# A change to a kernel

A Trainium2 kernel in Tile for eight cores. Each change is traced through the code before it is run; then its result is given, and at the end why.

## The inputs

From the reference program:

~~~python
kernel_name = 'mk_seq_postln_d1_jaxref_r4_318cc2'
_drawn_inputs = setup_float32
def setup_float32(seed: int=0):
    np.random.seed(seed)
    _w = jnp.asarray
    def _L0_attn_setup():
        import jax, jax.numpy as jnp
        import numpy as np
        key = jax.random.key(0)
        ks = jax.random.split(key, 5)
        B, S, D = (1, 1024, 512)
        H, Dh = (16, 128)
        scale = 1.0 / np.sqrt(D).astype(np.float32)
        return {'x': jax.random.normal(ks[0], (B, S, D), dtype=jnp.float32), 'W_K': jax.random.normal(ks[1], (H, Dh, D), dtype=jnp.float32) * scale, 'W_Q': jax.random.normal(ks[2], (H, Dh, D), dtype=jnp.float32) * scale, 'W_V': jax.random.normal(ks[3], (H, Dh, D), dtype=jnp.float32) * scale, 'W_O': jax.random.normal(ks[4], (D, H * Dh), dtype=jnp.float32) * scale}
    _L0_attn_in = _L0_attn_setup()
    def _L0_ffn_setup():
        import jax, jax.numpy as jnp
        import numpy as np
        B, T = (1, 128)
        DIM = 512
        MOE_INTER = 352
        N_EXPERTS = 64
        TOPK = 6
        N_SHARED = 2
        SHARED_INTER = N_SHARED * MOE_INTER
        CAPACITY = 128
        ROUTE_SCALE = 1.0
        key = jax.random.key(0)
        ks = jax.random.split(key, 8)
        def w(k, shape, fan_in):
            return jax.random.normal(k, shape, jnp.float32) * fan_in ** (-0.5)
        return {'x': jax.random.normal(ks[0], (B, T, DIM), jnp.float32), 'gate_w': w(ks[1], (N_EXPERTS, DIM), DIM), 'w1': w(ks[2], (N_EXPERTS, MOE_INTER, DIM), DIM), 'w2': w(ks[3], (N_EXPERTS, DIM, MOE_INTER), MOE_INTER), 'w3': w(ks[4], (N_EXPERTS, MOE_INTER, DIM), DIM), 'sw1': w(ks[5], (SHARED_INTER, DIM), DIM), 'sw2': w(ks[6], (DIM, SHARED_INTER), SHARED_INTER), 'sw3': w(ks[7], (SHARED_INTER, DIM), DIM)}
    _L0_ffn_in = _L0_ffn_setup()
    _d = {'L0_attn_x': _L0_attn_in['x'], 'L0_attn_W_K': _L0_attn_in['W_K'], 'L0_attn_W_Q': _L0_attn_in['W_Q'], 'L0_attn_W_V': _L0_attn_in['W_V'], 'L0_attn_W_O': _L0_attn_in['W_O'], 'L0_ffn_gate_w': _L0_ffn_in['gate_w'], 'L0_ffn_w1': _L0_ffn_in['w1'], 'L0_ffn_w2': _L0_ffn_in['w2'], 'L0_ffn_w3': _L0_ffn_in['w3'], 'L0_ffn_sw1': _L0_ffn_in['sw1'], 'L0_ffn_sw2': _L0_ffn_in['sw2'], 'L0_ffn_sw3': _L0_ffn_in['sw3']}
    _x0 = _d['L0_attn_x']
    _d['L0_attn_x'] = jax.random.normal(jax.random.fold_in(jax.random.key(0), 1), (1, 2048, 512), dtype=_x0.dtype)
    del _x0
    return _d
def setup_float32(seed=0):
    import zlib
    import numpy as np
    out = dict(_drawn_inputs(seed))
    spreads = {}
    factors = {}
    for name, (base, spread) in spreads.items():
        noise = np.random.default_rng([zlib.crc32(name.encode()), seed]).standard_normal(out[name].shape)
        drawn = base * np.exp(spread * noise) if base else spread * noise
        out[name] = jnp.asarray(drawn.astype(out[name].dtype))
    for name, factor in factors.items():
        out[name] = (out[name] * factor).astype(out[name].dtype)
    return out
def setup_inputs():
    return {k: jnp.asarray(v).astype(jnp.bfloat16) for k, v in setup_float32(0).items()}
~~~

## The kernel

This version passes the check below.

~~~python
import concourse.bass as bass
import concourse.tile as tile
from concourse import mybir
AX = ("core_a", "core_b", "hbm")
BF = mybir.dt.bfloat16
F32 = mybir.dt.float32
I32 = mybir.dt.int32
U32 = mybir.dt.uint32
ACT = mybir.ActivationFunctionType
OP = mybir.AluOpType
AXX = mybir.AxisListType.X
ET = mybir.EngineType
SAFE_LO, SAFE_HI = 1e-20, 1e30
RG = [list(range(8))]
def input_shard_spec():
    return {
        "L0_attn_W_K": (AX, None, None),
        "L0_attn_W_Q": (AX, None, None),
        "L0_attn_W_V": (AX, None, None),
        "L0_attn_W_O": (None, AX),
        "L0_ffn_w1": (AX, None, None),
        "L0_ffn_w2": (AX, None, None),
        "L0_ffn_w3": (AX, None, None),
        "L0_ffn_sw1": (AX, None),
        "L0_ffn_sw3": (AX, None),
        "L0_ffn_sw2": (None, AX),
    }
def kernel(tc, ins, outs):
    nc = tc.nc
    x = ins["L0_attn_x"]
    x = x[0, :, :]
    out = outs[0][0, :, :]
    WK, WQ, WV, WO = (ins["L0_attn_W_" + s] for s in "KQVO")
    GW, W1, W2, W3, SW1, SW2, SW3 = (
        ins["L0_ffn_" + s] for s in ("gate_w", "w1", "w2", "w3", "sw1", "sw2", "sw3")
    )
    pid = nc.partition_id()
    from contextlib import ExitStack
    with ExitStack() as st:
        cst = st.enter_context(tc.tile_pool(name="cst", bufs=1))
        ps_b = st.enter_context(tc.tile_pool(name="ps_b", bufs=4, space=bass.MemoryType.PSUM))
        ps_z = st.enter_context(tc.tile_pool(name="ps_z", bufs=4, space=bass.MemoryType.PSUM))
        dr = st.enter_context(tc.tile_pool(name="dr", bufs=1, space=bass.MemoryType.DRAM))
        wk = st.enter_context(tc.tile_pool(name="wk", bufs=1))
        wn = st.enter_context(tc.tile_pool(name="wn", bufs=3))
        pp = st.enter_context(tc.tile_pool(name="pp", bufs=4))
        ident = cst.tile([128, 128], BF, name="ident")
        nc.gpsimd.memset(ident[:], 1.0)
        nc.gpsimd.affine_select(out=ident[:], in_=ident[:], compare_op=OP.is_equal, fill=0.0, base=0,
                                pattern=[[-1, 128]], channel_multiplier=1)
        evac_n = [0]
        def evac(o, i):
            evac_n[0] += 1
            if evac_n[0] % 2:
                nc.vector.tensor_copy(o, i)
            else:
                nc.scalar.copy(o, i)
        wq_ns = []
        for j, W in enumerate((WQ, WK, WV)):
            wq_ns.append(wn.tile([128, 2, 512], BF, name="wq_n%d" % j, tag="a1"))
            (nc.scalar if j % 2 == 0 else nc.sync).dma_start(out=wq_ns[j][:], in_=W.rearrange("h p d -> p h d"))
        x_sbs = [cst.tile([128, 8, 512], BF, name="x_sb%d" % i, tag="big%d" % i) for i in range(2)]
        for j in range(8):
            (nc.scalar if j % 2 else nc.sync).dma_start(out=x_sbs[j // 4][:, 2 * (j % 4):2 * (j % 4) + 2, :],
                              in_=x[256 * j:256 * (j + 1), :].rearrange("(t p) d -> p t d", p=128))
        wo_n = wn.tile([128, 4, 256], BF, name="wo_n", tag="a3")
        nc.scalar.dma_start(out=wo_n[:], in_=WO.rearrange("(a p) f -> p a f", p=128))
        s1_n = wn.tile([88, 2, 512], BF, name="s1_n", tag="a3")
        nc.scalar.dma_start(out=s1_n[:, 0, :], in_=SW1[:, :])
        nc.scalar.dma_start(out=s1_n[:, 1, :], in_=SW3[:, :])
        s2_n = wn.tile([128, 4, 88], BF, name="s2_n", tag="a2")
        nc.scalar.dma_start(out=s2_n[:], in_=SW2.rearrange("(a p) f -> p a f", p=128))
        gw_n = wn.tile([64, 512], BF, name="gw_n", tag="a2")
        nc.scalar.dma_start(out=gw_n[:], in_=GW[:, :])
        x_own = cst.tile([128, 2, 512], BF, name="x_own", tag="x_own")
        for c in range(2):
            nc.sync.dma_start(out=x_own[:, c, :], in_=x[bass.ds(pid * 128 + c * 1024, 128), :])
        Xd = dr.tile([2048, 512], BF, name="Xd")
        Pd = dr.tile([2176, 512], BF, name="Pd")
        triu = cst.tile([128, 128], BF, name="triu")
        nc.gpsimd.memset(triu[:], 1.0)
        nc.gpsimd.affine_select(out=triu[:], in_=triu[:], compare_op=OP.is_ge, fill=0.0, base=0,
                                pattern=[[1, 128]], channel_multiplier=-1)
        mhalf = cst.tile([128, 1], F32, name="mhalf")
        nc.gpsimd.memset(mhalf[:], -0.5)
        onef = cst.tile([128, 1], F32, name="onef")
        nc.gpsimd.memset(onef[:], 1.0)
        ones = cst.tile([128, 128], BF, name="ones")
        nc.gpsimd.memset(ones[:], 1.0)
        io16 = cst.tile([128, 16], F32, name="io16")
        nc.gpsimd.iota(io16[:], pattern=[[1, 16]], base=0, channel_multiplier=0, allow_small_or_imprecise_dtypes=True)
        tok2 = cst.tile([128, 2], F32, name="tok2")
        nc.gpsimd.iota(tok2[:], pattern=[[1, 2]], base=0, channel_multiplier=2, allow_small_or_imprecise_dtypes=True)
        qpos = cst.tile([128, 16], F32, name="qpos")
        nc.gpsimd.iota(qpos[:], pattern=[[128, 16]], base=0, channel_multiplier=1, allow_small_or_imprecise_dtypes=True)
        t256 = cst.tile([128, 8, 64], BF, name="t256")
        nc.gpsimd.iota(t256[:], pattern=[[256, 8], [0, 64]], base=0, channel_multiplier=0, allow_small_or_imprecise_dtypes=True)
        dump = cst.tile([128, 1], F32, name="dump")
        nc.gpsimd.iota(dump[:], pattern=[[0, 1]], base=2048, channel_multiplier=1, allow_small_or_imprecise_dtypes=True)
        bd = cst.tile([128, 8, 8], F32, name="bd")
        nc.gpsimd.memset(bd[:], 1.0)
        nc.gpsimd.affine_select(out=bd[:], in_=bd[:], compare_op=OP.is_ge, fill=0.0, base=0,
                                pattern=[[-16, 8], [0, 8]], channel_multiplier=1)
        nc.gpsimd.affine_select(out=bd[:], in_=bd[:], compare_op=OP.is_ge, fill=0.0, base=15,
                                pattern=[[16, 8], [0, 8]], channel_multiplier=-1)
        hm = cst.tile([128, 16], F32, name="hm")
        nc.gpsimd.memset(hm[:], 0.0)
        for e in range(8):
            nc.gpsimd.affine_select(out=hm[:], in_=hm[:], compare_op=OP.not_equal, fill=1.0, base=-16 * e,
                                    pattern=[[-1, 16]], channel_multiplier=1)
        wT = cst.tile([128, 3, 4, 256], BF, name="wT")
        for j in range(3):
            t = ps_b.tile([128, 4, 256], BF, name="tr", tag="b")
            for h in range(2):
                for dk in range(4):
                    nc.tensor.transpose(t[:, dk, h * 128:(h + 1) * 128], wq_ns[j][:, h, dk * 128:(dk + 1) * 128], ident[:])
            evac(wT[:, j, :, :], t[:])
        xTs = [cst.tile([128, 4, 1024], BF, name="xT%d" % i, tag="big%d" % (2 + i)) for i in range(2)]
        def xpose(tt):
            t = ps_b.tile([128, 4, 256], BF, name="tr", tag="b")
            for a in range(2):
                for dk in range(4):
                    nc.tensor.transpose(t[:, dk, a * 128:(a + 1) * 128], x_sbs[tt // 4][:, 2 * (tt % 4) + a, dk * 128:(dk + 1) * 128], ident[:])
            evac(xTs[tt // 4][:, :, (tt % 4) * 256:(tt % 4 + 1) * 256], t[:])
        qT = cst.tile([128, 2, 2048], BF, name="qT", tag="big5")
        kT = cst.tile([128, 2, 2048], BF, name="kT", tag="big6")
        v1 = cst.tile([128, 16, 2, 129], BF, name="v1", tag="big7")
        nc.vector.memset(v1[:, :, :, 128:129], 1.0)
        def qkv(g):
            for j, dst in ((0, qT), (1, kT)):
                for h in range(2):
                    m = ps_b.tile([128, 512], F32, name="mm", tag="b")
                    for dk in range(4):
                        nc.tensor.matmul(m[:], lhsT=wT[:, j, dk, h * 128:(h + 1) * 128],
                                         rhs=xTs[g // 2][:, dk, (g % 2) * 512:(g % 2 + 1) * 512], start=dk == 0, stop=dk == 3)
                    evac(dst[:, h, g * 512:(g + 1) * 512], m[:])
            for tp in range(2):
                m = ps_b.tile([128, 2, 256], F32, name="mm", tag="b")
                for a in range(2):
                    t = g * 4 + tp * 2 + a
                    for dk in range(4):
                        nc.tensor.matmul(m[:, a, :], lhsT=xTs[t // 8][:, dk, (t % 8) * 128:(t % 8 + 1) * 128], rhs=wT[:, 2, dk, :],
                                         start=dk == 0, stop=dk == 3)
                t0 = g * 4 + tp * 2
                evac(v1[:, t0:t0 + 2, :, 0:128], m[:].rearrange("p a (h e) -> p a h e", h=2))
        SC = 1.0 / float(128.0) ** 0.5
        zTs = [cst.tile([128, 8, 2, 128], BF, name="zT%d" % c, tag="zT%d" % c) for c in range(2)]
        rsums = [cst.tile([128, 2, 8], F32, name="rsum%d" % c) for c in range(2)]
        flags = {}
        def guard_flag(c):
            ok = wk.tile([128, 2, 16], F32, name="ok")
            okc = wk.tile([128, 1], F32, name="okc")
            rs = rsums[c][:].rearrange("p h t -> p (h t)")
            nc.vector.tensor_scalar(ok[:, 0, :], rs, SAFE_LO, None, op0=OP.is_ge)
            nc.vector.scalar_tensor_tensor(ok[:, 1, :], rs, SAFE_HI, ok[:, 0, :], op0=OP.is_le, op1=OP.mult, accum_out=okc[:])
            m = ps_b.tile([128, 512], F32, name="mm", tag="b")
            nc.tensor.matmul(m[0:1, 0:1], lhsT=okc[:], rhs=onef[:], start=True, stop=True)
            flags[c] = cst.tile([1, 1], I32, name="cnt%d" % c)
            nc.vector.tensor_copy(flags[c][:], m[0:1, 0:1])
        def guard(c):
            v = nc.values_load(flags[c][:], min_val=0, max_val=2048)
            with tc.If(v < 2048):
                for h in range(2):
                    with tc.For_i(0, 8, 1) as qt:
                        safe_attn(c, h, qt)
        def safe_attn(c, h, qt):
            nch = 2 * c + 2
            mx = wk.tile([128, 4], F32, name="mx")
            nb = wk.tile([128, 1], F32, name="nb")
            thr = wk.tile([128, 1], F32, name="thr")
            nc.vector.tensor_copy(thr[:], qpos[:, bass.ds(qt + c * 8, 1)])
            rm = wk.tile([128, 2, 512], F32, name="rm", tag="zr")
            r, mk = rm[:, 0, :], rm[:, 1, :]
            def scores(j):
                s = ps_b.tile([128, 512], F32, name="s", tag="b")
                nc.tensor.matmul(s[:], lhsT=qT[:, h, bass.ds(qt * 128 + c * 1024, 128)], rhs=kT[:, h, j * 512:(j + 1) * 512],
                                 start=True, stop=True)
                nc.gpsimd.iota(mk, pattern=[[1, 512]], base=j * 512, channel_multiplier=0, allow_small_or_imprecise_dtypes=True)
                nc.vector.tensor_scalar(mk, mk, thr[:], -3e38, op0=OP.is_gt, op1=OP.mult)
                nc.vector.tensor_tensor(r, s[:], mk, op=OP.add)
            for j in range(nch):
                scores(j)
                nc.vector.tensor_reduce(mx[:, j:j + 1], r, axis=AXX, op=OP.max)
            nc.vector.tensor_reduce(nb[:], mx[:, 0:nch], axis=AXX, op=OP.max)
            z = ps_z.tile([128, 2, 256], F32, name="z", tag="z")
            for j in range(nch):
                scores(j)
                nc.vector.tensor_scalar(r, r, nb[:], None, op0=OP.subtract)
                P = pp.tile([128, 512], BF, name="P")
                nc.scalar.activation(P[:], r, ACT.Exp, scale=SC)
                t = ps_b.tile([128, 4, 128], BF, name="tr", tag="b")
                for a in range(4):
                    nc.tensor.transpose(t[:, a, :], P[:, a * 128:(a + 1) * 128], ident[:])
                PT = pp.tile([128, 512], BF, name="P")
                nc.vector.tensor_copy(PT[:], t[:].rearrange("p a q -> p (a q)"))
                for a in range(4):
                    k = 4 * j + a
                    nc.tensor.matmul(z[:, 0, 0:129], lhsT=PT[:, a * 128:(a + 1) * 128], rhs=v1[:, k, h, :],
                                     start=k == 0, stop=k == 4 * nch - 1)
            nc.vector.reciprocal(nb[:], z[:, 0, 128:129])
            zn = pp.tile([128, 512], BF, name="P")
            nc.vector.tensor_scalar(zn[:, 0:128], z[:, 0, 0:128], nb[:], None, op0=OP.mult)
            t = ps_b.tile([128, 4, 128], BF, name="tr", tag="b")
            nc.tensor.transpose(t[:, 0, :], zn[:, 0:128], ident[:])
            nc.vector.tensor_copy(zTs[c][:, bass.ds(qt, 1), h, :], t[:, 0:1, :])
        def attn(g, h):
            c = g // 2
            zz = [ps_z.tile([128, 2, 256], F32, name="z", tag="z") for _ in range(2)]
            kts = list(range(4 * g, 4 * g + 4)) + list(range(4 * g))
            for kt in kts:
                off = max(0, kt - 4 * g) * 128
                s = ps_b.tile([128, 512], F32, name="s", tag="b")
                nc.tensor.matmul(s[:, off:512], lhsT=kT[:, h, kt * 128:(kt + 1) * 128],
                                 rhs=qT[:, h, g * 512 + off:(g + 1) * 512], start=True, stop=True)
                P = pp.tile([128, 512], BF, name="P")
                nc.scalar.activation(P[:, off:512], s[:, off:512], ACT.Exp, scale=SC)
                if kt >= 4 * g:
                    nc.gpsimd.affine_select(out=P[:, off:off + 128], in_=P[:, off:off + 128], compare_op=OP.is_ge,
                                            fill=0.0, base=0, pattern=[[1, 128]], channel_multiplier=-1)
                for qt in range(off // 128, 4):
                    last = kts[-1] if g > 0 else 4 * g + qt
                    nc.tensor.matmul(zz[qt // 2][:, qt % 2, 0:129], lhsT=P[:, qt * 128:(qt + 1) * 128], rhs=v1[:, kt, h, :],
                                     start=kt == 4 * g and qt % 2 == 0, stop=kt == last, skip_group_check=True)
            zn = wk.tile([128, 4, 128], BF, name="zn", bufs=2)
            for i in range(2):
                rec = wk.tile([128, 2], F32, name="rec", bufs=2)
                rs = rsums[c][:, h, (g % 2) * 4 + 2 * i:(g % 2) * 4 + 2 * i + 2]
                nc.vector.tensor_copy(rs, zz[i][:, :, 128])
                nc.vector.reciprocal(rec[:], rs)
                nc.vector.tensor_tensor(zn[:, 2 * i:2 * i + 2, :], zz[i][:, :, 0:128],
                                        rec[:].unsqueeze(2).to_broadcast([128, 2, 128]), op=OP.mult)
            t = ps_b.tile([128, 4, 128], BF, name="tr", tag="b")
            for qt in range(4):
                nc.tensor.transpose(t[:, qt, :], zn[:, qt, :], ident[:])
            r0 = (g % 2) * 4
            nc.vector.tensor_copy(zTs[c][:, r0:r0 + 4, h, :], t[:])
        for tt in range(4):
            xpose(tt)
        for g in range(2):
            qkv(g)
        pk = cst.tile([128, 2240], BF, name="pk", tag="pk")
        nc.gpsimd.memset(pk[:, 1728:2240], 0.0)
        for a2 in range(1):
            t = ps_b.tile([128, 2, 512], BF, name="tr", tag="b")
            for h in range(2):
                for a in range(4):
                    nc.tensor.transpose(t[:, h, a * 128:(a + 1) * 128], wo_n[:, a, h * 128:(h + 1) * 128], ident[:])
            evac(pk[:, 0:1024].rearrange("p (h d) -> p h d", h=2), t[:])
            t = ps_b.tile([128, 2, 4, 88], BF, name="tr", tag="b")
            for w in range(2):
                for dk in range(4):
                    nc.tensor.transpose(t[:, w, dk, :], s1_n[:, w, dk * 128:(dk + 1) * 128], ident[0:88, 0:88])
            evac(pk[:, 1024:1728].rearrange("p (w k i) -> p w k i", w=2, k=4), t[:])
            t = ps_b.tile([128, 512], BF, name="tr", tag="b")
            for a in range(4):
                nc.tensor.transpose(t[0:88, a * 128:(a + 1) * 128], s2_n[:, a, :], ident[:])
            evac(pk[0:88, 1728:2240], t[0:88, :])
        wpk = cst.tile([128, 8, 2240], BF, name="wpk", tag="wpk")
        with tc.collective(replica_groups=RG, shared_outs=[wpk[:]], sems=1, stream="w") as cc:
            inc = cc.remote_dma_broadcast_einops(wpk[:], pk[:], remote_sem=cc.sems[0], repeat="R p f -> S p R f")
            cc.wait_inc(cc.sems[0], inc, acquire=[wpk[:]])
        gwT = cst.tile([128, 4, 64], BF, name="gwT")
        t = ps_b.tile([128, 4, 64], BF, name="tr", tag="b")
        for dk in range(4):
            nc.tensor.transpose(t[:, dk, :], gw_n[:, dk * 128:(dk + 1) * 128], ident[0:64, 0:64])
        evac(gwT[:], t[:])
        x1 = cst.tile([128, 2, 512], F32, name="x1", tag="pk")
        x1T = cst.tile([128, 4, 2, 128], BF, name="x1T")
        ABs = []
        Ms = []
        def layernorm(dst, src, tag):
            stt = wk.tile([128, 6], F32, name="st")
            nc.vector.bn_stats(stt[:], src)
            mv = wk.tile([128, 2], F32, name="mv")
            nc.vector.bn_aggr(mv[:], stt[:])
            rs = wk.tile([128, 1], F32, name="rs")
            nc.vector.tensor_scalar(rs[:], mv[:, 1:2], 1e-5, None, op0=OP.add)
            nc.gpsimd.tensor_tensor(rs[:], rs[:], mhalf[:], op=OP.pow)
            nc.vector.tensor_scalar(dst, src, mv[:, 0:1], rs[:], op0=OP.subtract, op1=OP.mult)
        zrs = {}
        def send_z(c):
            zr = zrs[c] = wk.tile([128, 8, 2, 128], BF, name="zr")
            with tc.collective(replica_groups=RG, shared_outs=[zr[:]], sems=1, stream="z%d" % c) as cc:
                inc = cc.remote_dma_broadcast_einops(
                    zr[:].rearrange("p r h t -> p r (h t)"), zTs[c][:].rearrange("p s h t -> p s (h t)"),
                    remote_sem=cc.sems[0], rearrange="R p S f -> S p R f")
                cc.wait_inc(cc.sems[0], inc, acquire=[zr[:]])
        xbs = {}
        def oproj(c):
            zr = zrs[c]
            m = ps_b.tile([128, 512], F32, name="mm", tag="b")
            for s in range(8):
                for h in range(2):
                    nc.tensor.matmul(m[:], lhsT=zr[:, s, h, :], rhs=wpk[:, s, h * 512:(h + 1) * 512],
                                     start=s == 0 and h == 0, stop=s == 7 and h == 1)
            r = wk.tile([128, 512], F32, name="res")
            nc.vector.tensor_tensor(r[:], m[:], x_own[:, c, :], op=OP.add)
            layernorm(x1[:, c, :], r[:], "a%d" % c)
            xb = xbs[c] = wk.tile([128, 512], BF, name="xb")
            nc.vector.tensor_copy(xb[:], x1[:, c, :])
            with tc.collective(replica_groups=RG, shared_outs=[Xd[:]], sems=1, stream="x%d" % c) as cc:
                inc = cc.remote_dma_broadcast_einops(
                    Xd[:].rearrange("(r p c) f -> p r c f", p=128, c=2)[:, :, c, :], xb[:],
                    remote_sem=cc.sems[0], repeat="R p f -> S p R f", exact_deps=True)
                cc.wait_inc(cc.sems[0], inc, acquire=[Xd[:]])
        Ges = {}
        def router(c):
            xb = xbs[c]
            t = ps_b.tile([128, 4, 128], BF, name="tr", tag="b")
            for dk in range(4):
                nc.tensor.transpose(t[:, dk, :], xb[:, dk * 128:(dk + 1) * 128], ident[:])
            nc.scalar.copy(x1T[:, :, c, :], t[:])
            m = ps_b.tile([128, 512], F32, name="mm", tag="b")
            for dk in range(4):
                nc.tensor.matmul(m[:, 0:64], lhsT=x1T[:, dk, c, :], rhs=gwT[:, dk, :], start=dk == 0, stop=dk == 3)
            lg = wk.tile([128, 64], F32, name="lg")
            nc.vector.tensor_copy(lg[:], m[:, 0:64])
            t8 = wk.tile([128, 8], F32, name="t8")
            nc.vector.max(t8[:], lg[:])
            nm = wk.tile([128, 1], F32, name="nm")
            nc.vector.tensor_scalar(nm[:], t8[:, 0:1], -1.0, None, op0=OP.mult)
            ex = wk.tile([128, 64], F32, name="ex")
            sm = wk.tile([128, 1], F32, name="sm")
            nc.scalar.activation(ex[:], lg[:], ACT.Exp, bias=nm[:], accum_out=sm[:])
            rc = wk.tile([128, 1], F32, name="rc")
            nc.vector.reciprocal(rc[:], sm[:])
            nc.vector.tensor_scalar(ex[:], ex[:], rc[:], 1e-30, op0=OP.mult, op1=OP.max)
            G = wk.tile([128, 64], BF, name="G")
            nc.vector.scalar_tensor_tensor(G[:], lg[:], t8[:, 5:6], ex[:], op0=OP.is_ge, op1=OP.mult)
            m = ps_b.tile([128, 512], BF, name="tr", tag="b")
            nc.tensor.transpose(m[0:64, 0:128], G[:], ident[:])
            GT = wk.tile([64, 128], BF, name="GT")
            nc.vector.tensor_copy(GT[:], m[0:64, 0:128])
            Ge = Ges[c] = wk.tile([8, 8, 128], BF, name="Ge")
            with tc.collective(replica_groups=RG, shared_outs=[Ge[:]], sems=1, stream="g%d" % c) as cc:
                inc = cc.remote_dma_broadcast_einops(Ge[:], GT[:], remote_sem=cc.sems[0],
                                                     rearrange="R (S e) t -> S e R t")
                cc.wait_inc(cc.sems[0], inc, acquire=[Ge[:]])
        def slots(c):
            Ge = Ges[c]
            m = ps_b.tile([128, 512], BF, name="tr", tag="b")
            for T in range(8):
                nc.tensor.transpose(m[:, T * 8:(T + 1) * 8], Ge[:, T, :], ident[0:8, 0:8])
            M = cst.tile([128, 64], BF, name="M%d" % c)
            nc.vector.tensor_scalar(M[:], m[:, 0:64], 0.0, None, op0=OP.is_gt)
            Gt = wk.tile([128, 64], F32, name="Gt")
            nc.scalar.copy(Gt[:], m[:, 0:64])
            Ms.append(M)
            m = ps_b.tile([128, 512], F32, name="mm", tag="b")
            first = True
            if c == 1:
                for T in range(8):
                    nc.tensor.matmul(m[:, 0:64], lhsT=ones[:], start=first, stop=False, skip_group_check=True,
                                     rhs=Ms[0][:, T * 8:(T + 1) * 8].unsqueeze(1).to_broadcast([128, 8, 8]))
                    first = False
            nc.tensor.matmul(m[:, 0:64], lhsT=triu[:], rhs=M[:], start=first, stop=False, skip_group_check=True)
            for T in range(7):
                k = 7 - T
                nc.tensor.matmul(m[:, (T + 1) * 8:64], lhsT=ones[:], start=False, stop=T == 6, skip_group_check=True,
                                 rhs=M[:, T * 8:(T + 1) * 8].unsqueeze(1).to_broadcast([128, k, 8]))
            pf = wk.tile([128, 64], F32, name="pf")
            nc.vector.tensor_scalar(pf[:], M[:], -4096.0, 4095.0, op0=OP.mult, op1=OP.add)
            pi = wk.tile([128, 64], I32, name="pi")
            nc.vector.tensor_tensor(pi[:], pf[:], m[:, 0:64], op=OP.add)
            hi = wk.tile([128, 64], I32, name="hi")
            lo = wk.tile([128, 64], I32, name="lo")
            nc.vector.tensor_scalar(lo[:], pi[:], 7, None, op0=OP.bitwise_and)
            nc.vector.tensor_scalar(hi[:], pi[:], 3, None, op0=OP.arith_shift_right)
            B = wk.tile([128, 8, 4, 64], BF, name="B%d" % c, bufs=1)
            B0 = B[:, :, 0, :].rearrange("p t (e l) -> p t e l", e=8)
            nc.vector.tensor_tensor(B0, lo[:].rearrange("p (t e) -> p t e", t=8).unsqueeze(3).to_broadcast([128, 8, 8, 8]),
                                    io16[:, 0:8].unsqueeze(1).unsqueeze(1).to_broadcast([128, 8, 8, 8]), op=OP.is_equal)
            A = wk.tile([128, 64, 16], BF, name="A%d" % c, bufs=1)
            nc.vector.tensor_tensor(A[:], hi[:].unsqueeze(2).to_broadcast([128, 64, 16]),
                                    io16[:].unsqueeze(1).to_broadcast([128, 64, 16]), op=OP.is_equal)
            nc.vector.tensor_scalar(B[:, :, 1, :], B[:, :, 0, :], tok2[:, c:c + 1], None, op0=OP.mult)
            nc.vector.tensor_tensor(B[:, :, 2, :], B[:, :, 0, :], t256[:], op=OP.mult)
            nc.vector.tensor_tensor(B[:, :, 3, :].rearrange("p t (e l) -> p t e l", e=8), B0,
                                    Gt[:].rearrange("p (t e) -> p t e", t=8).unsqueeze(3).to_broadcast([128, 8, 8, 8]), op=OP.mult)
            ABs.append((A, B))
        zero = wk.tile([128, 512], BF, name="xg", bufs=8)
        nc.gpsimd.memset(zero[:], 0.0)
        nc.sync.dma_start(out=Pd[:].rearrange("(a p) f -> p a f", p=128),
                          in_=zero[:].unsqueeze(1).to_broadcast([128, 17, 512]))
        w13T, w2T = {}, {}
        def wexp(e):
            a1 = wn.tile([128, 2, 2, 512], BF, name="a1")
            a3 = wn.tile([96, 2, 512], BF, name="a3")
            a2 = wn.tile([128, 4, 352], BF, name="a2")
            for w, W in enumerate((W1, W3)):
                nc.sync.dma_start(out=a1[:, w, :, :], in_=W[e, 0:256, :].rearrange("(a p) d -> p a d", p=128))
                nc.sync.dma_start(out=a3[:, w, :], in_=W[e, 256:352, :])
            nc.sync.dma_start(out=a2[:], in_=W2[e].rearrange("(a p) i -> p a i", p=128))
            tE = cst.tile([128, 4352], BF, name="wE%d" % e, tag="big%d" % e)
            t13 = tE[:, 0:2816].rearrange("p (w k i) -> p w k i", w=2, k=4)
            t2 = tE[:, 2816:4352].rearrange("p (c d) -> p c d", c=3)
            for w in range(2):
                t = ps_b.tile([128, 4, 256], BF, name="tr", tag="b")
                for a in range(2):
                    for dk in range(4):
                        nc.tensor.transpose(t[:, dk, a * 128:(a + 1) * 128], a1[:, w, a, dk * 128:(dk + 1) * 128], ident[:])
                evac(t13[:, w, :, 0:256], t[:])
            t = ps_b.tile([128, 2, 4, 96], BF, name="tr", tag="b")
            for w in range(2):
                for dk in range(4):
                    nc.tensor.transpose(t[:, w, dk, :], a3[:, w, dk * 128:(dk + 1) * 128], ident[0:96, 0:96])
            evac(t13[:, :, :, 256:352], t[:])
            t = ps_b.tile([128, 2, 512], BF, name="tr", tag="b")
            for ic in range(2):
                for a in range(4):
                    nc.tensor.transpose(t[:, ic, a * 128:(a + 1) * 128], a2[:, a, ic * 128:(ic + 1) * 128], ident[:])
            evac(t2[:, 0:2, :], t[:])
            t = ps_b.tile([128, 512], BF, name="tr", tag="b")
            for a in range(4):
                nc.tensor.transpose(t[0:96, a * 128:(a + 1) * 128], a2[:, a, 256:352], ident[:])
            evac(t2[0:96, 2, :], t[0:96, :])
            w13T[e] = t13
            w2T[e] = t2
        base = cst.tile([128, 2, 512], F32, name="base", tag="zT1")
        hs = cst.tile([88, 8, 256], BF, name="hs", tag="zT0")
        def shared_h(s):
            m1 = ps_b.tile([128, 512], F32, name="mm", tag="b")
            for w in range(2):
                for dk in range(4):
                    o = 1024 + w * 352 + dk * 88
                    nc.tensor.matmul(m1[0:88, w * 256:(w + 1) * 256], lhsT=wpk[:, s, o:o + 88],
                                     rhs=x1T[:, dk, :, :].rearrange("p c t -> p (c t)"), start=dk == 0, stop=dk == 3)
            sg = wk.tile([88, 256], F32, name="sg", bufs=2)
            nc.scalar.activation(sg[:], m1[0:88, 0:256], ACT.Silu)
            nc.vector.tensor_tensor(hs[:, s, :], sg[:], m1[0:88, 256:512], op=OP.mult)
        for h in range(2):
            for g in range(2):
                attn(g, h)
        guard_flag(0)
        for tt in range(4, 8):
            xpose(tt)
        qkv(2)
        guard(0)
        send_z(0)
        qkv(3)
        oproj(0)
        attn(2, 0)
        router(0)
        attn(2, 1)
        slots(0)
        attn(3, 0)
        attn(3, 1)
        guard_flag(1)
        guard(1)
        send_z(1)
        wexp(0)
        wexp(1)
        wexp(2)
        oproj(1)
        wexp(3)
        router(1)
        wexp(4)
        slots(1)
        for i in range(4):
            shared_h(i)
        m = ps_b.tile([128, 512], F32, name="mm", tag="b")
        n = 0
        for c in range(2):
            A, B = ABs[c]
            for T in range(8):
                nc.tensor.matmul(m[:, 0:256], lhsT=A[:, T * 8:(T + 1) * 8, :].rearrange("p e h -> p (e h)"),
                                 rhs=B[:, T, :, :].rearrange("p v l -> p (v l)"), start=n == 0, stop=n == 15)
                n += 1
        Dm = wk.tile([128, 4, 8, 8], F32, name="Dm", bufs=1)
        nc.vector.tensor_tensor(Dm[:], m[:, 0:256].rearrange("p (v e l) -> p v e l", v=4, e=8),
                                bd[:].unsqueeze(1).to_broadcast([128, 4, 8, 8]), op=OP.mult)
        D = wk.tile([128, 4, 8], F32, name="D", bufs=1)
        nc.vector.tensor_reduce(D[:], Dm[:].rearrange("p v e l -> p v l e"), axis=AXX, op=OP.add)
        L = wk.tile([128, 4, 16, 8], F32, name="L", bufs=1, tag="res")
        nc.vector.tensor_tensor(L[:], D[:].unsqueeze(2).to_broadcast([128, 4, 16, 8]),
                                hm[:].unsqueeze(1).unsqueeze(3).to_broadcast([128, 4, 16, 8]), op=OP.mult)
        m = ps_b.tile([128, 512], F32, name="mm", tag="b")
        for v in range(4):
            nc.tensor.matmul(m[:, v * 8:(v + 1) * 8], lhsT=L[:, v, :, :].rearrange("p h l -> p (h l)"),
                             rhs=bd[:, :, 0], start=True, stop=True)
        S = cst.tile([128, 4, 8], F32, name="S")
        nc.vector.tensor_copy(S[:].rearrange("p v e -> p (v e)"), m[:, 0:32])
        idf = wk.tile([128, 8], F32, name="idf")
        nc.vector.tensor_tensor(idf[:], S[:, 1, :], S[:, 2, :], op=OP.add)
        idg = cst.tile([128, 8], U32, name="idg")
        nc.vector.tensor_copy(idg[:], idf[:])
        nv = wk.tile([128, 8], F32, name="nv")
        nc.vector.tensor_scalar(nv[:], S[:, 0, :], -1.0, 1.0, op0=OP.mult, op1=OP.add)
        ids = cst.tile([128, 8], U32, name="ids")
        nc.vector.scalar_tensor_tensor(ids[:], nv[:], dump[:], idf[:], op0=OP.mult, op1=OP.add)
        xgs = []
        for e in range(8):
            xg = wk.tile([128, 512], BF, name="xg", bufs=8)
            nc.gpsimd.indirect_dma_start(out=xg[:], out_offset=None, in_=Xd[:],
                                         in_offset=bass.IndirectOffsetOnAxis(ap=idg[:, e:e + 1], axis=0))
            xgs.append(xg)
        for i in range(4, 8):
            shared_h(i)
        for c in range(2):
            m = ps_b.tile([128, 512], F32, name="mm", tag="b")
            for s in range(8):
                nc.tensor.matmul(m[:], lhsT=hs[:, s, c * 128:(c + 1) * 128], rhs=wpk[0:88, s, 1728:2240],
                                 start=s == 0, stop=s == 7)
            nc.vector.tensor_tensor(base[:, c, :], m[:], x1[:, c, :], op=OP.add)
        for e in range(5, 8):
            wexp(e)
        for e in range(8):
            xg = xgs[e]
            t = ps_b.tile([128, 4, 128], BF, name="tr", tag="b")
            for dk in range(4):
                nc.tensor.transpose(t[:, dk, :], xg[:, dk * 128:(dk + 1) * 128], ident[:])
            xe = wk.tile([128, 4, 128], BF, name="xe", bufs=2)
            nc.vector.tensor_copy(xe[:], t[:])
            h1 = ps_b.tile([128, 3, 128], F32, name="s", tag="b")
            h3 = ps_b.tile([128, 3, 128], F32, name="s", tag="b")
            for w, hh in enumerate((h1, h3)):
                for ic in range(3):
                    n = 128 if ic < 2 else 96
                    for dk in range(4):
                        nc.tensor.matmul(hh[0:n, ic, :], lhsT=w13T[e][:, w, dk, ic * 128:ic * 128 + n], rhs=xe[:, dk, :],
                                         start=dk == 0, stop=dk == 3)
            sg = wk.tile([128, 3, 128], F32, name="sge", bufs=2)
            hT = wk.tile([128, 3, 128], BF, name="hT", bufs=2)
            for (a, b, n) in ((0, 2, 128), (2, 3, 96)):
                nc.scalar.activation(sg[0:n, a:b, :], h1[0:n, a:b, :], ACT.Silu)
                nc.vector.tensor_tensor(hT[0:n, a:b, :], sg[0:n, a:b, :], h3[0:n, a:b, :], op=OP.mult)
            m = ps_b.tile([128, 512], F32, name="mm", tag="b")
            for ic in range(3):
                n = 128 if ic < 2 else 96
                nc.tensor.matmul(m[:], lhsT=hT[0:n, ic, :], rhs=w2T[e][0:n, ic, :], start=ic == 0, stop=ic == 2)
            y = wk.tile([128, 512], BF, name="y", bufs=3)
            nc.scalar.mul(y[:], m[:], S[:, 3, e:e + 1])
            nc.gpsimd.indirect_dma_start(out=Pd[:], out_offset=bass.IndirectOffsetOnAxis(ap=ids[:, e:e + 1], axis=0),
                                         in_=y[:], in_offset=None, compute_op=OP.add)
        pro = cst.tile([128, 9, 1024], BF, name="pro", tag="wpk")
        pr = pro[:, 8, :]
        with tc.collective(replica_groups=RG, shared_outs=[pr], shared_ins=[Pd[0:2048, :]], sems=1, stream="p") as cc:
            inc = cc.remote_dma_broadcast_einops(
                pr, Pd[0:2048, :].rearrange("(s p c) f -> (s p) (c f)", p=128, c=2),
                remote_sem=cc.sems[0], reduce="R (S p) f -> S p f", op=OP.add)
            cc.wait_inc(cc.sems[0], inc, acquire=[pr], acquire_for_writing=[Pd[0:2048, :]])
        ob = cst.tile([128, 1024], BF, name="ob", tag="x_own")
        for c in range(2):
            r = wk.tile([128, 512], F32, name="res")
            nc.vector.tensor_tensor(r[:], pr[:, c * 512:(c + 1) * 512], base[:, c, :], op=OP.add)
            layernorm(ob[:, c * 512:(c + 1) * 512], r[:], "f%d" % c)
        oe = pro[:, 0:8, :]
        with tc.collective(replica_groups=RG, shared_outs=[oe], sems=1, stream="o") as cc:
            inc = cc.remote_dma_broadcast_einops(oe, ob[:], remote_sem=cc.sems[0], repeat="R p f -> S p R f")
            cc.wait_inc(cc.sems[0], inc, acquire=[oe])
        for c in range(2):
            nc.sync.dma_start(out=out[c * 1024:(c + 1) * 1024, :].rearrange("(r p) f -> p r f", p=128),
                              in_=oe[:, :, c * 512:(c + 1) * 512])
~~~

## The check

Each version is built for the chip and then run in the instruction-level simulator with its race detector on. The run must end, and the outputs must be finite and agree with the reference within bounds. A version can fail by a data race, a semaphore race, a deadlock, NaN or inf, wrong values, a read of memory that it has not written, or a refusal by the build. The simulator fills memory that was never written with NaN and refuses most reads of bytes that still belong to an earlier tile. Tile gives a tile its slot at its first write; tiles of one tag take their slots in the order in which the code first writes them, while other ready work may be reordered; a deadlock over slots is found when the kernel is built.

## Change 1, to the kernel above

~~~diff
--- before.py
+++ after.py
@@ -1,6 +1,8 @@
 import concourse.bass as bass
 import concourse.tile as tile
 from concourse import mybir
+from concourse.kernels.custom_comms.operand import get_peer_info
+from concourse.libnrt import ArmIdentity, PhysicalAddress, logical_to_physical_core_id
 AX = ("core_a", "core_b", "hbm")
 BF = mybir.dt.bfloat16
 F32 = mybir.dt.float32
@@ -25,6 +27,17 @@
         "L0_ffn_sw3": (AX, None),
         "L0_ffn_sw2": (None, AX),
     }
+def root_routes():
+    routes, incs = {}, {}
+    for k in range(128):
+        arm = ArmIdentity(k, n=128)
+        rank = arm.logical % 8
+        root = logical_to_physical_core_id(arm.logical - rank)
+        peer = get_peer_info(arm.pa, PhysicalAddress.from_phys(root))
+        routes[k] = (rank, peer)
+        if rank:
+            incs[root] = incs.get(root, 0) + bin(peer.peer_dma_mask).count("1")
+    return routes, incs
 def kernel(tc, ins, outs):
     nc = tc.nc
     x = ins["L0_attn_x"]
@@ -35,6 +48,7 @@
         ins["L0_ffn_" + s] for s in ("gate_w", "w1", "w2", "w3", "sw1", "sw2", "sw3")
     )
     pid = nc.partition_id()
+    send_to, incs = root_routes()
     from contextlib import ExitStack
     with ExitStack() as st:
         cst = st.enter_context(tc.tile_pool(name="cst", bufs=1))
@@ -502,52 +516,84 @@
                 nc.tensor.matmul(m[:], lhsT=hs[:, s, c * 128:(c + 1) * 128], rhs=wpk[0:88, s, 1728:2240],
                                  start=s == 0, stop=s == 7)
             nc.vector.tensor_tensor(base[:, c, :], m[:], x1[:, c, :], op=OP.add)
-        for e in range(5, 8):
-            wexp(e)
-        for e in range(8):
-            xg = xgs[e]
+        xes, hhs = {}, {}
+        def exp_in(e):
             t = ps_b.tile([128, 4, 128], BF, name="tr", tag="b")
             for dk in range(4):
-                nc.tensor.transpose(t[:, dk, :], xg[:, dk * 128:(dk + 1) * 128], ident[:])
-            xe = wk.tile([128, 4, 128], BF, name="xe", bufs=2)
-            nc.vector.tensor_copy(xe[:], t[:])
-            h1 = ps_b.tile([128, 3, 128], F32, name="s", tag="b")
-            h3 = ps_b.tile([128, 3, 128], F32, name="s", tag="b")
-            for w, hh in enumerate((h1, h3)):
+                nc.tensor.transpose(t[:, dk, :], xgs[e][:, dk * 128:(dk + 1) * 128], ident[:])
+            xes[e] = wk.tile([128, 4, 128], BF, name="xe", bufs=3)
+            nc.vector.tensor_copy(xes[e][:], t[:])
+        def exp_up(e):
+            hh = [ps_z.tile([128, 3, 128], F32, name="hh", tag="z") for _ in range(2)]
+            for w in range(2):
                 for ic in range(3):
                     n = 128 if ic < 2 else 96
                     for dk in range(4):
-                        nc.tensor.matmul(hh[0:n, ic, :], lhsT=w13T[e][:, w, dk, ic * 128:ic * 128 + n], rhs=xe[:, dk, :],
+                        nc.tensor.matmul(hh[w][0:n, ic, :], lhsT=w13T[e][:, w, dk, ic * 128:ic * 128 + n], rhs=xes[e][:, dk, :],
                                          start=dk == 0, stop=dk == 3)
             sg = wk.tile([128, 3, 128], F32, name="sge", bufs=2)
             hT = wk.tile([128, 3, 128], BF, name="hT", bufs=2)
             for (a, b, n) in ((0, 2, 128), (2, 3, 96)):
-                nc.scalar.activation(sg[0:n, a:b, :], h1[0:n, a:b, :], ACT.Silu)
-                nc.vector.tensor_tensor(hT[0:n, a:b, :], sg[0:n, a:b, :], h3[0:n, a:b, :], op=OP.mult)
+                nc.scalar.activation(sg[0:n, a:b, :], hh[0][0:n, a:b, :], ACT.Silu)
+                nc.vector.tensor_tensor(hT[0:n, a:b, :], sg[0:n, a:b, :], hh[1][0:n, a:b, :], op=OP.mult)
+            hhs[e] = hT
+        def exp_down(e):
             m = ps_b.tile([128, 512], F32, name="mm", tag="b")
             for ic in range(3):
                 n = 128 if ic < 2 else 96
-                nc.tensor.matmul(m[:], lhsT=hT[0:n, ic, :], rhs=w2T[e][0:n, ic, :], start=ic == 0, stop=ic == 2)
+                nc.tensor.matmul(m[:], lhsT=hhs[e][0:n, ic, :], rhs=w2T[e][0:n, ic, :], start=ic == 0, stop=ic == 2)
             y = wk.tile([128, 512], BF, name="y", bufs=3)
             nc.scalar.mul(y[:], m[:], S[:, 3, e:e + 1])
             nc.gpsimd.indirect_dma_start(out=Pd[:], out_offset=bass.IndirectOffsetOnAxis(ap=ids[:, e:e + 1], axis=0),
                                          in_=y[:], in_offset=None, compute_op=OP.add)
+        with tc.manual_schedule(engines={ET.PE}):
+            exp_in(0)
+            exp_in(1)
+            exp_up(0)
+            for e in range(8):
+                if e + 5 < 8:
+                    wexp(e + 5)
+                if e + 2 < 8:
+                    exp_in(e + 2)
+                if e + 1 < 8:
+                    exp_up(e + 1)
+                exp_down(e)
         pro = cst.tile([128, 9, 1024], BF, name="pro", tag="wpk")
-        pr = pro[:, 8, :]
-        with tc.collective(replica_groups=RG, shared_outs=[pr], shared_ins=[Pd[0:2048, :]], sems=1, stream="p") as cc:
-            inc = cc.remote_dma_broadcast_einops(
-                pr, Pd[0:2048, :].rearrange("(s p c) f -> (s p) (c f)", p=128, c=2),
-                remote_sem=cc.sems[0], reduce="R (S p) f -> S p f", op=OP.add)
-            cc.wait_inc(cc.sems[0], inc, acquire=[pr], acquire_for_writing=[Pd[0:2048, :]])
+        pr, oe = pro[:, 8, :], pro[:, 0:8, :]
         ob = cst.tile([128, 1024], BF, name="ob", tag="x_own")
-        for c in range(2):
-            r = wk.tile([128, 512], F32, name="res")
-            nc.vector.tensor_tensor(r[:], pr[:, c * 512:(c + 1) * 512], base[:, c, :], op=OP.add)
-            layernorm(ob[:, c * 512:(c + 1) * 512], r[:], "f%d" % c)
-        oe = pro[:, 0:8, :]
-        with tc.collective(replica_groups=RG, shared_outs=[oe], sems=1, stream="o") as cc:
-            inc = cc.remote_dma_broadcast_einops(oe, ob[:], remote_sem=cc.sems[0], repeat="R p f -> S p R f")
-            cc.wait_inc(cc.sems[0], inc, acquire=[oe])
-        for c in range(2):
-            nc.sync.dma_start(out=out[c * 1024:(c + 1) * 1024, :].rearrange("(r p) f -> p r f", p=128),
-                              in_=oe[:, :, c * 512:(c + 1) * 512])
+        Pv = Pd[0:2048, :].rearrange("(s h p c) f -> h s p (c f)", s=8, h=2, c=2)
+        with tc.collective(replica_groups=RG, shared_outs=[pr], shared_ins=[Pd[0:2048, :]], sems=2, stream="p") as cc:
+            for hf in range(2):
+                pp_ = pr[64 * hf:64 * hf + 64, :]
+                inc = cc.remote_dma_broadcast_einops(pp_, Pv[hf], remote_sem=cc.sems[hf], reduce="R S p f -> S p f", op=OP.add)
+                cc.wait_inc(cc.sems[hf], inc, acquire=[pp_], acquire_for_writing=[Pd[0:2048, :]])
+        with tc.collective(replica_groups=RG, shared_outs=[oe], sems=2, stream="o") as cc:
+            for hf in range(2):
+                P = slice(64 * hf, 64 * hf + 64)
+                rr = wk.tile([128, 2, 512], F32, name="rr", tag="zr")
+                st2 = wk.tile([128, 2, 6], F32, name="st2", bufs=2)
+                mv2 = wk.tile([128, 2, 2], F32, name="mv2", bufs=2)
+                rs2 = wk.tile([128, 2], F32, name="rs2", bufs=2)
+                nb2 = wk.tile([128, 2], F32, name="nb2", bufs=2)
+                nc.vector.tensor_tensor(rr[P], pr[P].rearrange("p (c f) -> p c f", c=2), base[P], op=OP.add)
+                for c in range(2):
+                    nc.vector.bn_stats(st2[P, c, :], rr[P, c, :])
+                    nc.vector.bn_aggr(mv2[P, c, :], st2[P, c, :])
+                nc.vector.tensor_scalar(rs2[P], mv2[P, :, 1], 1e-5, None, op0=OP.add)
+                nc.gpsimd.tensor_tensor(rs2[P], rs2[P], mhalf[P].to_broadcast([64, 2]), op=OP.pow)
+                nc.vector.scalar_tensor_tensor(nb2[P], mv2[P, :, 0], -1.0, rs2[P], op0=OP.mult, op1=OP.mult)
+                nc.vector.tensor_scalar(ob[P, 0:512], rr[P, 0, :], mv2[P, 0, 0:1], rs2[P, 0:1], op0=OP.subtract, op1=OP.mult)
+                nc.scalar.activation(ob[P, 512:1024], rr[P, 1, :], ACT.Identity, scale=rs2[P, 1:2], bias=nb2[P, 1:2])
+                for arm in tc.SwitchCoreId([ET.Pool], n=128):
+                    rank, root = send_to[int(arm)]
+                    if rank:
+                        cc.remote_dma(oe[P, rank, :], ob[P, :], remote_sem=cc.sems[hf], pid=root.peer_pid,
+                                      routing_id=root.peer_routing_id, dma_engine_mask=root.peer_dma_mask)
+                    else:
+                        cc.wait_entry_barrier(synchronizes=[oe[P, :, :]])
+                        nc.gpsimd.tensor_copy(oe[P, 0, :], ob[P, :])
+                        cc.wait_inc(cc.sems[hf], incs[int(arm)], acquire=[oe[P, 1:8, :]])
+                for c in range(2):
+                    (nc.sync if c else nc.scalar).dma_start(
+                        out=out[c * 1024:(c + 1) * 1024, :].rearrange("(r p) f -> p r f", p=128)[P],
+                        in_=oe[P, :, c * 512:(c + 1) * 512])
~~~

### Trace

1. Hunks in order.
   - Imports add `get_peer_info`, `ArmIdentity`, `PhysicalAddress` and `logical_to_physical_core_id`.
   - `root_routes` builds, for 128 arms, a rank (`arm.logical % 8`), a peer route to the group's rank 0, and a count per root.
   - The expert loop becomes `exp_in`, `exp_up`, `exp_down`. `xe` goes from 2 to 3 buffers, `h1`/`h3` move from `ps_b` tag `b` to `ps_z` tag `z`, `wexp(5..7)` moves inside, and PE order is fixed by `manual_schedule`.
   - Collective `p` splits into partitions 0-63 and 64-127 with two semaphores.
   - The final layernorm is done per half with `rr` (tag `zr`), `st2`, `mv2`, `rs2`, `nb2`.
   - Collective `o` turns from an all-gather into sends to the root under `tc.SwitchCoreId`. The output DMAs move inside the half loop.

2. Expert pipeline, slots. Does the fixed PE order ask for a slot whose release comes later on PE?
   - PE order: in0, in1, up0; then at e=0 wexp5, in2, up1, down0; at e=1 wexp6, in3, up2, down1; at e=2 wexp7, in4, up3, down2; at e=7 only down7.
   - `xe`: in2 takes the third slot. in3 needs xe0, last read by up0, which is earlier.
   - `z`: up0 takes two banks and up1 two more. up2 needs the banks of up0, freed by the Silu and multiply of expert 0, which need nothing from PE after up0.
   - `hT`: up2 writes the slot of hT0, read last by down0, which precedes up2.
   - `y` has 3 slots, freed by the scatter DMA. No cycle.

3. Are weights in place? `exp_up(5)` runs at e=4 and `wexp(5)` at e=0; `exp_up(7)` runs at e=6 and `wexp(7)` at e=2. `w13T[e] = t13` is set before use by name. The tags `big5` to `big7` held qT, kT and v1, whose last readers are in `attn` and `guard(1)`, earlier on PE.

4. PSUM shape: `[128, 3, 128]` fp32 is 1536 bytes, inside one 2 KiB bank. The three `ic` groups in one bank run one after another. The Trainium skill says a `first_mm` clears bits and not data, so finished columns survive. The attention tiles of tag `z` also fit one bank, so four slots remain four banks.

5. SBUF space, in bytes per partition, padded to 32.
   - `cst`: 69632 for eight `big` tags, 35840 `wpk`, 8192 `zT`, 6144 `wT`, 4480 `pk`, 2048 `x_own`, 2048 `x1T`, 1024 `t256`, 2496 for the rest: 131904.
   - `wk`: 12288 for A and B, 8192 `xg`, 4096 `zr`, 3072 each for `xe`, `sge` and `y`, 2048 each for `zn`, `res`, `Ge` and `sg`, 1536 `hT`, 1024 each for `xb` and `Dm`, 320 for the four new statistics tags, 2912 small: 48800.
   - `wn`: 3 x (4096 + 2048 + 2816) = 26880. `pp`: 4096.
   - Total 211680 against about 208 KiB. It fits, with about 1,200 left; `rr` is 4096, the size of `zr`.

6. Collective `p`. Does the new index agree with the old? `(s h p c)` with h=2, c=2 and p=64 gives row s*256 + h*128 + p*2 + c. The old row was s*256 + p128*2 + c with p128 = 64h + p, which is equal. Half hf lands in `pr[64*hf:64*hf+64, :]`, under its own `cc.sems[hf]`. `acquire_for_writing` of Pd comes once per half, but no line writes Pd after the scatters. How the builder treats the second acquire is not printed.

7. Layernorm per half. `rr[P]` reads `pr` and `base` on the same partitions, starting at 0 or 64. `bn_aggr` writes both entries of `mv2[P, c, :]` before `mv2[P, :, 1]` is read. `nb2 = -mean*rs`, and the Identity gives rs*x - mean*rs, the same value as the vector form. No GpSimd operand is in PSUM. `ob` halves are written before they are sent. The second `rr` waits for the first one's readers through one slot.

8. Collective `o`, root. Rank 0 copies `ob[P]` to `oe[P, 0, :]` and waits for `incs` on `cc.sems[hf]`, the sum of popcounts of the seven senders' masks, with `acquire=[oe[P, 1:8, :]]`. Each sender r writes `oe[P, r, :]` once per half, so slots 0 to 7 are all filled on the root and each semaphore serves one half. What one `remote_dma` adds beyond its mask's engines is not printed; the count follows the mask consistently.

9. Collective `o`, ranks 1 to 7. The arm body is only `cc.remote_dma(oe[P, rank, :], ob[P, :], ...)` with the root as peer, so the destination is the root's `oe`. Who writes `oe` on core 3? The removed all-gather `repeat="R p f -> S p R f"` did, on every core. Now there is no local copy, no arriving send and no wait there.
   Yet the output DMAs stand after the switch: `in_=oe[P, :, c * 512:(c + 1) * 512]` runs on every core. For hf=0, core 3 reads `oe[0:64, 0:8, 0:512]`, none of which any printed line wrote on core 3.

10. What lies in those bytes? `pro` has tag `wpk`, bufs=1, so `oe`, the first 16384 bytes per partition, lies over `wpk`, which every core filled earlier with packed weights. On core 3, `pro` gets only `pr` at byte 16384 and up. The read finds bytes still holding the earlier tile. Could the host ignore the outputs of ranks 1 to 7? That would excuse the values; the read itself still happens. Whether declaring `shared_outs=[oe]` counts as a rewrite of those bytes for the simulator is not printed.

11. Weighing. The pipeline, space, indices and root gather close. The read in step 9 occurs on seven of eight cores on every schedule, in the first half. The check refuses such reads, so the forecast is a stale-tile read. The main doubt is that sending only to a root suggests only the root's output matters, and that the claim on `oe` may cover those bytes.

Verdict before the run: it reads memory that it has not written, or goes out of bounds (chance of passing: 45 in 100).

### Result

The version read memory that it had not written, or went out of bounds.

~~~text
concourse.bass_interp.WorkerFailure: Worker process crashed during simulation: 2 (exit code 1), 3 (exit code 1), 4 (exit code 1), 5 (exit code 1), 6 (exit code 1), 7 (exit code 1), 8 (exit code 1)
Worker 2 raised RuntimeError: Attempt to read data for sbuf tensor pro_2999 (id: 334) accessed memory that's potentially conflicting with
- wpk_400 (line 272, id: 39)
(The other workers' errors are in this exception's `raised`, and on stderr.)
~~~

## Trying a fix

Step 9 found this fault. Workers 2 to 8, the seven non-root cores, read `pro_2999` through `oe` where bytes still belong to `wpk_400` (tag `wpk`). The stores after the switch set it off. A repair must let only cores whose `oe` is filled store it; moving the stores into the rank 0 arm keeps the root gather.

~~~diff
--- before.py
+++ after.py
@@ -594,6 +594,6 @@
                         nc.gpsimd.tensor_copy(oe[P, 0, :], ob[P, :])
                         cc.wait_inc(cc.sems[hf], incs[int(arm)], acquire=[oe[P, 1:8, :]])
-                for c in range(2):
-                    (nc.sync if c else nc.scalar).dma_start(
-                        out=out[c * 1024:(c + 1) * 1024, :].rearrange("(r p) f -> p r f", p=128)[P],
-                        in_=oe[P, :, c * 512:(c + 1) * 512])
+                        for c in range(2):
+                            nc.gpsimd.dma_start(
+                                out=out[c * 1024:(c + 1) * 1024, :].rearrange("(r p) f -> p r f", p=128)[P],
+                                in_=oe[P, :, c * 512:(c + 1) * 512])
~~~

The stores now run only in the rank 0 arm, on Pool, the engine that the switch covers, and wait for that arm's count before reading slots 1 to 7. The local copy fills slot 0. No space or count changes, and peers need nothing from the root's stores. The main risk is that ranks 1 to 7 leave `out` unwritten, which fails if the check compares every core's output; DMAs in only some arms are a smaller one. Chance of passing: 62 in 100.

The patched version passed the check.

The pass confirms that the check accepts ranks 1 to 7 writing nothing to `out`; it does not show whether other users of `out` need it there, and the patched version was not run on a chip. The patch cures the fault and keeps the root gather. It gives up issuing the stores from `nc.sync` and `nc.scalar`: both now go through Pool, where the first half's stores may hold the second half's `OP.pow` behind the gather.

## Why change 1 failed

The deciding rule, from the check, is that most reads of bytes that still belong to an earlier tile are refused, here the stores' read of `oe`; declaring `shared_outs=[oe]` writes nothing. Before the change, the `oe` all-gather filled every core's `oe` ahead of the stores. A chip would not refuse the read: the non-root ranks would store old weights to their `out`, which the passing run shows the check does not need from them.

The trace in hindsight. The forecast was right; steps 9 and 10 found the cause. Step 8 is false in "waits for `incs`": `cc.wait_inc` only declares the count, and the root's later accesses of the acquired `oe` wait. Step 9 is false in "no wait there": a dependent after the join waits for the largest arm total, padded on the other ranks, but that fills no bytes. Step 6 is false in "under its own `cc.sems[hf]`" for the landing: with `reduce=` that semaphore counts the reads of this core's Pd, to a total of 64. The failing run settles step 10's doubt about the claim on `oe`, and the passing run its question about the host, for this check. Step 8's mask count rested on unprinted code; the patched version passed with it unchanged.

To carry over. When an all-gather becomes a gather to one root, check on every other rank that each remaining reader of the gathered tile either has an earlier writer of its bytes there or does not run on that rank, as when it sits inside the root's arm.
